# A change to a kernel

A Trainium2 kernel in Tile for eight cores. Each change is traced through the code before it is run; then its result is given, and at the end why.

## The inputs

From the reference program:

~~~python
kernel_name = 'mk_conv_preact_d2_conv_nchw384_25aa02'
def setup_float32(seed: int = 0):
    np.random.seed(seed)
    _w = jnp.asarray
    def _rec_inputs():
        import jax
        import jax.numpy as jnp
        _gk = jax.random.key(0)
        x = -0.0001538 + 1 * jax.random.normal(jax.random.fold_in(_gk, 1), (4, 384, 64, 64), jnp.float32)
        return x
    x = _rec_inputs()
    def _L0_conv_setup():
        import jax, jax.numpy as jnp
        import numpy as np
        DIM = 384
        D_STATE = 16
        D_CONV = 4
        EXPAND = 2
        D_INNER = EXPAND * DIM
        DT_RANK = DIM // 16
        B_SZ, H_SP, W_SP = (4, 64, 64)
        def _silu(v):
            return v * jax.nn.sigmoid(v)
        key = jax.random.key(0)
        ks = jax.random.split(key, 12)
        s = lambda k, shape, scale: jax.random.normal(k, shape, dtype=jnp.float32) * scale
        x = jax.random.normal(ks[0], (B_SZ, DIM, H_SP, W_SP), dtype=jnp.float32)
        inputs = {'x': x, 'ln_w': jnp.ones((DIM,), jnp.float32), 'ln_b': jnp.zeros((DIM,), jnp.float32), 'in_proj_w': s(ks[1], (2 * D_INNER, DIM), DIM ** (-0.5)), 'conv_w': s(ks[2], (D_INNER, 1, D_CONV), D_CONV ** (-0.5)), 'conv_b': s(ks[3], (D_INNER,), 0.02), 'x_proj_w': s(ks[4], (DT_RANK + 2 * D_STATE, D_INNER), D_INNER ** (-0.5)), 'dt_w': s(ks[5], (D_INNER, DT_RANK), DT_RANK ** (-0.5)), 'dt_b': s(ks[6], (D_INNER,), 0.5) - 4.0, 'A_log': jnp.log(jnp.broadcast_to(jnp.arange(1, D_STATE + 1, dtype=jnp.float32), (D_INNER, D_STATE))), 'D': jnp.ones((D_INNER,), jnp.float32), 'out_proj_w': s(ks[7], (DIM, D_INNER), D_INNER ** (-0.5))}
        return inputs
    _L0_conv_all = _L0_conv_setup()
    _L0_conv_in = {k: v for k, v in _L0_conv_all.items() if k in ('ln_w', 'ln_b', 'in_proj_w', 'conv_w', 'conv_b', 'x_proj_w', 'dt_w', 'dt_b', 'A_log', 'D', 'out_proj_w', )}
    del _L0_conv_all
    def _L1_conv_setup():
        import jax, jax.numpy as jnp
        import numpy as np
        K, P, S, HEADS = (3, 1, 2, 12)
        key = jax.random.key(0)
        ks = jax.random.split(key, 6)
        B, C, H, W = (8, 384, 64, 64)
        k4h = K ** 4 * HEADS
        return {'x': jax.random.normal(ks[0], (B, C, H, W), jnp.float32), 'attn_w': jax.random.normal(ks[1], (k4h, C), jnp.float32) * 0.02, 'attn_b': jnp.zeros((k4h,), jnp.float32), 'conv_w': jax.random.normal(ks[2], (K * K * C, C), jnp.float32) * np.sqrt(2.0 / (K * K * C)), 'proj_w': jax.random.normal(ks[3], (C, C), jnp.float32) * 0.02, 'proj_b': jnp.zeros((C,), jnp.float32)}
    _L1_conv_all = _L1_conv_setup()
    _L1_conv_in = {k: v for k, v in _L1_conv_all.items() if k in ('attn_w', 'attn_b', 'conv_w', 'proj_w', 'proj_b', )}
    del _L1_conv_all
    return {
        "x": x,
        "L0_conv_ln_w": _L0_conv_in["ln_w"],
        "L0_conv_ln_b": _L0_conv_in["ln_b"],
        "L0_conv_in_proj_w": _L0_conv_in["in_proj_w"],
        "L0_conv_conv_w": _L0_conv_in["conv_w"],
        "L0_conv_conv_b": _L0_conv_in["conv_b"],
        "L0_conv_x_proj_w": _L0_conv_in["x_proj_w"],
        "L0_conv_dt_w": _L0_conv_in["dt_w"],
        "L0_conv_dt_b": _L0_conv_in["dt_b"],
        "L0_conv_A_log": _L0_conv_in["A_log"],
        "L0_conv_D": _L0_conv_in["D"],
        "L0_conv_out_proj_w": _L0_conv_in["out_proj_w"],
        "L1_conv_attn_w": _L1_conv_in["attn_w"],
        "L1_conv_attn_b": _L1_conv_in["attn_b"],
        "L1_conv_conv_w": _L1_conv_in["conv_w"],
        "L1_conv_proj_w": _L1_conv_in["proj_w"],
        "L1_conv_proj_b": _L1_conv_in["proj_b"],
    }
def setup_inputs():
    return {k: jnp.asarray(v).astype(jnp.bfloat16) for k, v in setup_float32(0).items()}
~~~

## The kernel

This version passes the check below. Parts that the changes do not touch are left out, as marked.

~~~python
import numpy as np
import concourse.bass as bass
from concourse import mybir
from concourse.replica_groups import get_cc_xor_peer_info
BF = mybir.dt.bfloat16
F32 = mybir.dt.float32
ALU = mybir.AluOpType
ACT = mybir.ActivationFunctionType
AX = mybir.AxisListType
ET = mybir.EngineType
T = 512
NCH = 8
NS = 16
# ... lines 14 to 28 left out
def kernel(tc, ins, outs):
# ... lines 30 to 32 left out
    V, S, G, PE = nc.vector, nc.scalar, nc.gpsimd, nc.tensor
# ... lines 34 to 44 left out
    R_d = [nc.dram_tensor(f"red{k}", [128, 8, 3 * T], BF, kind="Internal") for k in range(NCH)]
    D_d = [nc.dram_tensor(f"bdiag{h}", [128, 4, 128, 8], BF, kind="Internal") for h in range(2)]
    X_d = [nc.dram_tensor(f"xdbl{k}", [56, 8, T], BF, kind="Internal") for k in range(NCH)]
    C_d = [nc.dram_tensor(f"cst{k}", [NS, T], BF, kind="Internal") for k in range(NCH)]
# ... lines 49 to 56 left out
    at_d = nc.dram_tensor("at_d", [544, 9, 108], BF, kind="Internal")
    X1_d = nc.dram_tensor("x1pad", [384, 68 * 64], BF, kind="Internal")
    with tc.sbuf_pool(name="keep", bufs=1) as keep:
        ident = keep.tile([128, 128], BF, name="ident")
        ones_row = keep.tile([1, 128], BF, name="ones_row")
        V.memset(ones_row[:], 1.0)
        onesm = keep.tile([128, 128], BF, name="onesm")
        V.memset(onesm[:], 1.0)
        onesf = keep.tile([128, 128], F32, name="onesf")
        V.memset(onesf[:], 1.0)
        gmask = keep.tile([128, 3, 384], BF, name="gmask")
        flags = keep.tile([128, 4], F32, name="flags")
        hbuf = keep.tile([128, 48, 512], BF, name="hbuf")
        hflat = hbuf[:].rearrange("p a f -> p (a f)")
        convT = hflat[:, 0:10368].rearrange("p (t k o) -> p t k o", t=3, k=9)
        attnT = hflat[:, 10752:13668].rearrange("p (t o) -> p t o", t=3)
        projT = hflat[:, 13668:14820].rearrange("p (t o) -> p t o", t=3)
        xf = hflat[:, 14848:21568].rearrange("p (t r w) -> p t r w", t=3, r=35)
        attnb = keep.tile([1, 972], BF, name="attnb")
        projb32 = keep.tile([128, 3], F32, name="projb32")
        imask = keep.tile([128, GP], F32, name="imask")
        e2 = keep.tile([128, 3, 2, NCH], F32, name="e2")
        s2 = keep.tile([128, 3], F32, name="s2")
        b2 = keep.tile([128, 3], F32, name="b2")
        def gn_sums(pool, psum, e, nq, tag):
            es = pool.tile([128, 3, 2, 3, nq], BF, name=f"es_{tag}")
            er = pool.tile([128, 3, 2, nq], F32, name=f"er_{tag}")
            V.tensor_copy(es[:, :, :, 0, :], e)
            V.tensor_tensor(er[:], e, es[:, :, :, 0, :], ALU.subtract)
            V.tensor_copy(es[:, :, :, 1, :], er[:])
            V.tensor_tensor(es[:, :, :, 2, :], er[:], es[:, :, :, 1, :], ALU.subtract)
            gp = psum.tile([128, 512], F32, name="m")
            w = 6 * nq
            for ct in range(3):
                kts = [kt for kt in range(3) if abs(kt - ct) < 2]
                for kt in kts:
                    PE.matmul(gp[:, w * ct:w * ct + w], gmask[:, kt, 128 * ct:128 * ct + 128],
                              es[:, kt].rearrange("p a s b -> p (a s b)"), start=(kt == kts[0]), stop=(kt == kts[-1]))
            return gp
        def gn_coeffs(pool, gp, nq, inv, s, b, tag):
            g = pool.tile([128, 3, 2], F32, name=f"g_{tag}")
            V.tensor_reduce(g[:], gp[:, 0:18 * nq].rearrange("p (c a b) -> p c a b", c=3, a=2), axis=AX.X, op=ALU.add)
            V.tensor_scalar(g[:], g[:], inv, None, ALU.mult)
            var = pool.tile([128, 3], F32, name=f"var_{tag}")
# ... lines 101 to 108 stand in the diff
            inT = mw.tile([128, 3, 768], BF, name="inT")
            wb = mw.tile([128, 6], F32, name="wb")
            xpT = mw.tile([128, 3, 56], BF, name="xpT")
            dtT = mw.tile([24, 384], BF, name="dtT")
            outT = mw.tile([128, 3, 384], BF, name="outT")
            cdiag = mw.tile([128, 3, 4, 128], BF, name="cdiag")
            convb = mw.tile([128, 3], F32, name="convb")
            dtb = mw.tile([128, 3], F32, name="dtb")
            aneg = mw.tile([128, 3, NS], F32, name="aneg")
# ... lines 118 to 123 stand in the diff
            bsum = mw.tile([128, 2], F32, name="bsum")
            hs = [[hbuf[:, 3 * n + j, :] for n in range(NS)] for j in range(3)]
            xall = hbuf[:, 0:24, :].rearrange("p (c q) f -> p c (q f)", c=3)
            xsq = hbuf[:, 24:48, :].rearrange("p (c q) f -> p c (q f)", c=3)
            lnsum = mw.tile([128, 2, 32], F32, name="lnsum")
            lnvar = mw.tile([128, 32], F32, name="lnvar")
            state = [dict() for _ in range(NCH)]
            LNE = 12
            def ln_sums(lp, tb0, tb1, o):
                for tb in range(tb0, tb1):
                    sl = slice(128 * tb, 128 * tb + 128)
                    for kt in range(3):
                        PE.matmul(lp[:, o:o + 4], xall[:, kt, sl], coef[:, kt, 0:2, :].rearrange("p a b -> p (a b)"),
                                  start=(kt == 0), stop=(kt == 2))
                    for kt in range(3):
                        PE.matmul(lp[:, o + 4:o + 6], xsq[:, kt, sl], coef[:, kt, 2, :], start=(kt == 0), stop=(kt == 2))
                    o += 6
            def ln_rest(lp, tb0, tb1):
                n = tb1 - tb0
                v = lp[:, 0:6 * n].rearrange("p (t c) -> p t c", c=6)
                m_, q_, w_ = lnsum[:, 0, tb0:tb1], lnsum[:, 1, tb0:tb1], lnvar[:, tb0:tb1]
                V.tensor_reduce(m_, v[:, :, 0:2], axis=AX.X, op=ALU.add)
                V.tensor_reduce(q_, v[:, :, 2:6], axis=AX.X, op=ALU.add)
                V.tensor_scalar(m_, m_, bsum[:, 0:1], 1.0 / 384.0, ALU.add, ALU.mult)
                V.tensor_scalar(q_, q_, bsum[:, 1:2], 1.0 / 384.0, ALU.add, ALU.mult)
# ... lines 149 to 157 stand in the diff
                cwn = pw.tile([128, 3, 4], BF, name="cwn")
                cbn = pw.tile([128, 3], BF, name="cbn")
                lnw = pw.tile([128, 3], BF, name="lnw")
                lnb = pw.tile([128, 3], BF, name="lnb")
                dtn = pw.tile([128, 3, 24], BF, name="dtn")
                dtbn = pw.tile([128, 3], BF, name="dtbn")
                aln = pw.tile([128, 3, NS], BF, name="aln")
                dn = pw.tile([128, 3], BF, name="dn")
                on = pw.tile([128, 3, 384], BF, name="on")
# ... lines 167 to 170 left out
                S.dma_start(out=ident[:], in_=ident_d[:, :])
# ... lines 172 to 180 left out
                S.dma_start(out=lnw[:], in_=ins["L0_conv_ln_w"].rearrange("(t p) -> p t", p=128))
                S.dma_start(out=lnb[:], in_=ins["L0_conv_ln_b"].rearrange("(t p) -> p t", p=128))
# ... lines 183 to 191 left out
                sync.dma_start(out=flags[:], in_=flag_d[bass.ds(hb, 1), :, :].rearrange("a p f -> p (a f)"))
                def in_weights():
# ... lines 194 to 197 left out
                    for ct in range(3):
                        tp = pps.tile([128, 1024], BF, name="m")
                        for et in range(6):
                            PE.transpose(tp[:, 128 * et:128 * et + 128], wn[:, et, 128 * ct:128 * ct + 128], ident[:])
                        V.tensor_copy(wT[:, ct, :], tp[:, 0:768])
                        V.tensor_scalar(wS[:, ct, :], wT[:, ct, :], lnw32[:, ct:ct + 1], None, ALU.mult)
                    wbp = pps.tile([128, 512], F32, name="m")
                    for et in range(6):
                        for ct in range(3):
                            PE.matmul(wbp[:, et:et + 1], wT[:, ct, 128 * et:128 * et + 128], lnb[:, ct:ct + 1],
                                      start=(ct == 0), stop=(ct == 2))
                    V.tensor_copy(wb[:], wbp[:, 0:6])
                    for e0 in range(0, 768, 384):
                        cm = pps.tile([128, 512], F32, name="m")
                        for ct in range(3):
                            PE.matmul(cm[:, 0:384], onesm[:], wS[:, ct, e0:e0 + 384], start=(ct == 0), stop=(ct == 2))
                        for ct in range(3):
                            V.scalar_tensor_tensor(inT[:, ct, e0:e0 + 384], cm[:, 0:384], -1.0 / 384.0, wS[:, ct, e0:e0 + 384],
                                                   ALU.mult, ALU.add)
                st1 = pw.tile([128, 3, 2, 2], F32, name="st1")
                junk = pw.tile([128, 2048], BF, name="junk")
                for i, (ct, q) in enumerate(pieces_):
                    sl = slice(2048 * q, 2048 * q + 2048)
                    V.tensor_scalar(junk[:], xall[:, ct, sl], 1.0, 0.0, ALU.mult, ALU.add, accum_out=st1[:, ct, 0, q:q + 1])
                    S.activation(xsq[:, ct, sl], xall[:, ct, sl], ACT.Square, accum_out=st1[:, ct, 1, q:q + 1])
                    if i == 1:
                        in_weights()
                gn_coeffs(pw, gn_sums(pw, pps, st1[:], 2, "l0"), 2, 1.0 / (12 * 4096), sb1[:, 0:3], sb1[:, 3:6], "l0")
                cf = pw.tile([128, 3, 3], F32, name="cf")
                V.tensor_copy(cf[:, :, 0], sb1[:, 0:3])
                V.scalar_tensor_tensor(cf[:, :, 1], sb1[:, 0:3], 2.0, sb1[:, 3:6], ALU.mult, ALU.mult)
                V.tensor_tensor(cf[:, :, 2], sb1[:, 0:3], sb1[:, 0:3], ALU.mult)
# ... lines 230 to 233 left out
                V.tensor_tensor(bb[:, :, 1], sb1[:, 3:6], sb1[:, 3:6], ALU.mult)
                bp_ = pps.tile([128, 512], F32, name="m")
                for ct in range(3):
                    PE.matmul(bp_[:, 0:2], onesf[:], bb[:, ct, :], start=(ct == 0), stop=(ct == 2))
                V.tensor_copy(bsum[:], bp_[:, 0:2])
                lp0 = pps.tile([128, 512], F32, name="m")
                ln_sums(lp0, 0, 4, 0)
                ln_rest(lp0, 0, 4)
                state[0]["xr"] = ma.tile([128, 3, T], BF, name="xr", bufs=1)
                for ct in range(3):
# ... lines 244 to 249 stand in the diff
                V.tensor_copy(xpT[:], tp[:, 0:192].rearrange("p (a b) -> p a b", b=64)[:, :, 0:56])
                cw32 = pw.tile([128, 3, 4], F32, name="cw32")
                V.tensor_copy(cw32[:], cwn[:])
                V.tensor_copy(convb[:], cbn[:])
                V.tensor_copy(dtb[:], dtbn[:])
                for i in range(3):
                    for k in range(4):
                        G.tensor_scalar(cdiag[:, i, k, :], ident[:], cw32[:, i, k:k + 1], None, ALU.mult)
                tp = pps.tile([128, 1024], BF, name="m")
                for j in range(3):
                    PE.transpose(tp[0:24, 128 * j:128 * j + 128], dtn[:, j, :], ident[:])
                V.tensor_copy(dtT[:], tp[0:24, 0:384])
                S.activation(aneg[:], aln[:], ACT.Exp)
                V.tensor_scalar(aneg[:], aneg[:], -1.0, None, ALU.mult)
# ... lines 264 to 273 left out
                for j in range(3):
                    G.tensor_scalar(ddiag[:, j, :], ident[:], d32[:, j:j + 1], None, ALU.mult)
                for j in range(3):
                    tp = pps.tile([128, 1024], BF, name="m")
                    for ct in range(3):
                        PE.transpose(tp[:, 128 * ct:128 * ct + 128], on[:, ct, 128 * j:128 * j + 128], ident[:])
                    S.copy(outT[:, j, :], tp[:, 0:384])
            with (
                tc.sbuf_pool(name="ms", bufs=1) as ms,
                tc.psum_pool(name="psb", bufs=3) as psb,
                tc.psum_pool(name="psy", bufs=1) as psy,
            ):
# ... lines 286 to 289 left out
                xbt = mw.tile([128, 3, T + 4], BF, name="xbt")
                V.memset(xbt[:], 0.0)
                later = []
# ... lines 293 to 312 left out
                def weight_piece():
                    if loaded:
                        t, rows, dst, scale = loaded.pop(0)
                        tp = psm.tile([128, 1024], BF, name="m")
                        for ct in range(3):
                            PE.transpose(tp[:, 128 * ct:128 * ct + rows], t[0:rows, 128 * ct:128 * ct + 128], ident[0:rows, 0:rows])
                        def evac():
                            w = ma.tile([128, 3, 128], BF, name="wst")
                            S.mul(w[:, :, 0:rows], tp[:, 0:384].rearrange("p (a b) -> p a b", b=128)[:, :, 0:rows], scale)
                            sync.dma_start(out=dst, in_=w[:, :, 0:rows])
                        later.append(evac)
                    weight_load()
                def carry(kc, g0, g1):
                    V.tensor_tensor(state[kc]["cy"][:, g0:g1], state[kc]["a0"][:].rearrange("p n j -> p (n j)")[:, g0:g1],
                                    hbuf[:, g0:g1, T - 1], ALU.mult)
                def load_xo(kc):
                    if kc < NCH:
                        state[kc]["xo"] = ma.tile([128, 3, T], BF, name="xo", bufs=3)
                        sync.dma_start(out=state[kc]["xo"][:], in_=xin[:, :, T * kc:T * kc + T].rearrange("t p f -> p t f"))
                def feed(kc):
                    d = state[kc]
                    items = []
                    def load():
# ... lines 336 to 338 left out
                        if kc:
                            d["xr"] = ma.tile([128, 3, T], BF, name="xr", bufs=1)
                        rp = psm.tile([128, 512], F32, name="m")
                        for tb in range(4):
                            col = 4 * kc + tb
                            PE.matmul(rp[:, 128 * tb:128 * tb + 128], rstd[:, col:col + 1].to_broadcast([128, 128]), ident[:],
                                      start=True, stop=True)
                        def evac():
                            d["rb"] = ma.tile([128, T], BF, name="rb", bufs=1)
                            S.copy(d["rb"][:], rp[:])
                        later.append(evac)
                    items.append((0, load))
                    def norm():
                        V.tensor_tensor(d["xr"][:], d["xr"][:], d["rb"][:].unsqueeze(1).to_broadcast([128, 3, T]), ALU.mult)
                    def scaled(ct):
                        S.activation(d["xr"][:, ct, :], d["xo"][:, ct, :], ACT.Identity, scale=sb1[:, ct:ct + 1], bias=sb1[:, 3 + ct:4 + ct])
                    for ct in range(3):
                        if kc:
# ... lines 357 to 361 left out
                    def inp(i):
                        p = psm.tile([128, 512], F32, name="m")
                        for ct in range(3):
                            PE.matmul(p[:], inT[:, ct, 128 * i:128 * i + 128], d["xr"][:, ct, :], start=(ct == 0), stop=(ct == 2))
                        return p
                    def inproj(i):
                        p = inp(i)
                        later.append(lambda: S.activation(xbt[:, i, 4:T + 4], p[:], ACT.Identity, bias=wb[:, i:i + 1]))
                    for i in range(3):
                        items.append((8 + 2 * i, lambda i=i: inproj(i)))
                    def conv(i):
                        p = psm.tile([128, 512], F32, name="m")
                        for kk in range(4):
                            PE.matmul(p[:], cdiag[:, i, kk, :], xbt[:, i, 1 + kk:1 + kk + T], start=(kk == 0), stop=(kk == 3))
                        def evac():
                            if i == 0:
                                d["xc"] = ma.tile([128, 3, T], BF, name="xc")
                            S.activation(d["xc"][:, i, :], p[:], ACT.Silu, bias=convb[:, i:i + 1])
                        later.append(evac)
# ... lines 381 to 383 left out
                    def gate(j):
                        p = inp(3 + j)
                        def evac():
                            d["sz"][j] = ma.tile([128, T], BF, name=f"sz{j}")
                            S.activation(d["sz"][j][:], p[:], ACT.Silu, bias=wb[:, 3 + j:4 + j])
                        later.append(evac)
                    for j in range(3):
                        items.append(((17, 19, 21)[j], lambda j=j: gate(j)))
                    def xproj():
                        p = psm.tile([128, 512], F32, name="m")
                        for i in range(3):
                            PE.matmul(p[0:56, :], xpT[:, i, :], d["xc"][:, i, :], start=(i == 0), stop=(i == 2))
                        def evac():
                            d["xd"] = ma.tile([56, T], BF, name="xd")
                            S.copy(d["xd"][:], p[0:56, :])
                        later.append(evac)
                    items.append((18, xproj))
                    def xswap():
                        inc = pc.remote_dma_broadcast_einops(
                            X_d[kc][:, :, :], d["xd"][:], remote_sem=pc.sems[NCH + kc], repeat="R p f -> S p R f")
                        pc.wait_inc(pc.sems[NCH + kc], inc, acquire=[X_d[kc][:, :, :]])
                        d["xq"] = ma.tile([56, T], BF, name="xq", bufs=1)
                        sync.dma_start(out=d["xq"][:], in_=X_d[kc][:, bass.ds((pid // 2) * 2 + (1 - hb), 1), :].rearrange("p a f -> p (a f)"))
                    items.append((20, xswap))
                    def xsum():
                        V.tensor_tensor(d["xd"][:], d["xd"][:], d["xq"][:], ALU.add)
                        sync.dma_start(out=C_d[kc][:, :], in_=d["xd"][40:56, :])
                    items.append((29, xsum))
                    def btrans():
                        bp = psm.tile([128, 1024], BF, name="m")
                        for tb in range(4):
                            PE.transpose(bp[:, 64 * tb:64 * tb + 56], d["xd"][:, 128 * tb:128 * tb + 128], ident[0:56, 0:56])
                        def evac():
                            bt = ma.tile([128, 4, NS], BF, name="bt")
                            S.copy(bt[:], bp[:, 0:256].rearrange("p (a b) -> p a b", b=64)[:, :, 24:40])
                            d["cb"], d["D"] = [], []
# ... lines 420 to 428 stand in the diff
                                    sync.dma_start(out=cb[:], in_=C_d[kc][4 * c2:4 * c2 + 4, :].unsqueeze(0).to_broadcast([128, 4, T]))
                                    d["cb"].append(cb)
                        later.append(evac)
                    items.append((30, btrans))
                    def delta(j):
                        p = psm.tile([128, 512], F32, name="m")
                        PE.matmul(p[:], dtT[:, 128 * j:128 * j + 128], d["xd"][0:24, :], start=True, stop=True)
                        def evac():
                            if j == 0:
                                d["dt"] = ma.tile([128, 3, T], BF, name="dt")
                            S.activation(d["dt"][:, j, :], p[:], ACT.Softplus, bias=dtb[:, j:j + 1])
                        later.append(evac)
                    for j in range(3):
                        items.append(((32, 33, 36)[j], lambda j=j: delta(j)))
                    def mulu():
                        d["u"] = ma.tile([128, 3, T], BF, name="u", bufs=1)
                        V.tensor_tensor(d["u"][:], d["dt"][:], d["xc"][:], ALU.mult)
                    items.append((39, mulu))
                    def decay():
                        d["a0"] = ma.tile([128, NS, 3], F32, name="a0")
                        V.tensor_tensor(d["a0"][:], anegT[:], d["dt"][:, :, 0].unsqueeze(1).to_broadcast([128, NS, 3]), ALU.mult)
                        later.append(lambda: S.activation(d["a0"][:], d["a0"][:], ACT.Exp))
                        d["cy"] = ma.tile([128, 48], BF, name="cy")
                    if kc:
                        items.append((40, decay))
                        items.append((44, lambda: carry(kc, 0, 24)))
                    def utrans(tb):
                        if tb == 0:
                            d["uT"] = ma.tile([128, 4, 384], BF, name="uT")
                        tp = psm.tile([128, 1024], BF, name="m")
                        for a in range(2):
# ... lines 460 to 466 stand in the diff
                        items.append((0, weight_load))
                    if kc:
                        items.append((22, lambda: load_xo(kc + 1)))
                    if kc >= 1:
                        for s in (4, 24, 26, 28, 45, 47):
                            items.append((s, weight_piece))
                    return items
                def finish(k):
                    d = state[k]
                    d["yg"] = [None] * 3
                    items = []
                    def gated(j):
                        d["yg"][j] = ms.tile([128, T], BF, name=f"yg{j}")
                        V.tensor_tensor(d["yg"][j][:], d["y"][j][:], d["sz"][j][:], ALU.mult)
                    for j in range(3):
                        items.append((j + 3, lambda j=j: gated(j)))
                    def outproj(ct):
                        if ct == 0:
                            d["po"] = ms.tile([128, 3, T], BF, name="po")
                        p = psm.tile([128, 512], F32, name="m")
                        for j in range(3):
                            PE.matmul(p[:], outT[:, j, 128 * ct:128 * ct + 128], d["yg"][j][:], start=(j == 0), stop=False)
                        PE.matmul(p[:], fident[:], d["xo"][:, ct, :], start=False, stop=True)
                        later.append(lambda: S.copy(d["po"][:, ct, :], p[:]))
# ... lines 491 to 493 left out
                    def exchange():
                        inc = pc.remote_dma_broadcast_einops(
                            R_d[k][:, :, :], d["po"][:].rearrange("p t f -> p (t f)"),
                            remote_sem=pc.sems[k], repeat="R p f -> S p R f")
                        pc.wait_inc(pc.sems[k], inc, acquire=[R_d[k][:, :, :]])
                        d["xs"] = ms.tile([128, 3, T], BF, name="xs")
                        sync.dma_start(out=d["xs"][:], in_=R_d[k][:, bass.ds((pid // 2) * 2 + (1 - hb), 1), :].rearrange("p a (t f) -> p (a t) f", t=3))
                    items.append((11, exchange))
                    def combine(ct):
                        G.tensor_tensor(d["xs"][:, ct, :], d["xs"][:, ct, :], d["po"][:, ct, :], ALU.add)
# ... lines 504 to 508 left out
                    def stats(ct):
                        S.activation(d["po"][:, ct, :], d["xs"][:, ct, :], ACT.Square, accum_out=e2[:, ct, 1, k:k + 1])
                        S.activation(d["po"][:, ct, :], d["xs"][:, ct, :], ACT.Identity, accum_out=e2[:, ct, 0, k:k + 1])
# ... lines 512 to 514 left out
                NG = SL * NCH
                at_, bt_, hct = {}, {}, {}
                def loc(g):
                    s = g % SL
                    return state[g // SL], g // SL, s // 3, s % 3
                def emit_exp(g):
                    d, k, n, j = loc(g)
                    a = ms.tile([128, T], F32, name="a", bufs=LA + 1)
                    S.activation(a[:], d["dt"][:, j, :], ACT.Exp, scale=aneg[:, j, n:n + 1])
                    at_[g] = a
                def emit_b(g):
# ... lines 526 to 528 left out
                    bp = psb.tile([128, 512], F32, name="b")
                    tbs = (0, 1, 2, 3) if g % SL - 2 in BUSY else (0, 0, 1, 2, 3)
                    for i, tb in enumerate(tbs):
                        PE.matmul(bp[:, 128 * tb:128 * tb + 128], d["uT"][:, tb, 128 * j:128 * j + 128],
                                  d["D"][n // 8][:, tb, :, n % 8], start=True, stop=(k == 0 or i != len(tbs) - 4))
                        if k and i == len(tbs) - 4:
                            PE.matmul(bp[:, 0:1], ident[:], d["cy"][:, 3 * n + j:3 * n + j + 1], start=False, stop=True)
                    bt_[g] = bp
                def emit_scan(g):
                    d, k, n, j = loc(g)
                    h = hs[j][n]
                    V.tensor_tensor_scan(h, at_.pop(g)[:], bt_.pop(g)[:], 0.0, ALU.mult, ALU.add)
                    hc = ms.tile([128, T], BF, name="hc", bufs=6)
                    (V if g in (NG - 1, NG - 3, NG - 5) else G).tensor_tensor(hc[:], h, d["cb"][n // 4][:, n % 4, :], ALU.mult)
                    hct[g] = hc
                def emit_y(g):
# ... lines 545 to 547 left out
                    if n == 0:
                        d.setdefault("y", [None] * 3)[j] = psy.tile([128, 512], F32, name=f"y{j}")
                        PE.matmul(d["y"][j][:], ddiag[:, j, :], d["xc"][:, j, :], start=True, stop=False)
                    PE.matmul(d["y"][j][:], ident[:], hct.pop(g)[:], start=False, stop=(n == NS - 1))
                def flush():
                    todo = list(later)
                    later.clear()
                    for f in todo:
                        f()
                pr7 = ms.tile([128, 3, T], BF, name="pr7")
                def preload(s):
# ... lines 559 to 562 left out
                    if s == 35:
                        sync.dma_start(out=attnT, in_=attnT_d[:, :, :])
                        sync.dma_start(out=projT, in_=projT_d[:, :, :])
                        ab = ma.tile([128, 4, 384], BF, name="uT")
                        abf = ab[0:1].rearrange("p a b -> p (a b)")
                        sync.dma_start(out=abf[:, 0:972], in_=ins["L1_conv_attn_b"].rearrange("(o f) -> o f", o=1))
                        pb = ma.tile([128, NS, 3], BF, name="pb", bufs=1)
                        sync.dma_start(out=pb[:, 0, :], in_=ins["L1_conv_proj_b"].rearrange("(t p) -> p t", p=128))
                        sync.dma_start(out=imask[:], in_=imask_d[:, :])
                        state[7]["ab"] = abf, pb
                        state[7]["xe"] = ma.tile([128, 3, T], BF, name="xr", bufs=1)
                        sync.dma_start(out=state[7]["xe"][:], in_=x1v[:, :, 25 * 64:33 * 64])
                    if s == 42:
# ... lines 576 to 583 stand in the diff
                                           in_=x1v[:, :, bass.ds(hb * 2048 + 64 * r0, 64 * (r1 - r0))])
                def last_outproj():
                    d = state[NCH - 1]
                    d["po"] = ms.tile([128, 3, T], BF, name="po")
                    ps = [psm.tile([128, 512], F32, name="m") for _ in range(2)]
                    for ct in range(2):
                        PE.matmul(ps[ct][:], fident[:], d["xo"][:, ct, :], start=True, stop=False)
# ... lines 591 to 593 left out
                    for j in range(3):
                        emit_y(NG - 3 + j)
                        yg.append(ms.tile([128, T], BF, name=f"yg{j}"))
                        V.tensor_tensor(yg[j][:], d["y"][j][:], d["sz"][j][:], ALU.mult)
                        if j == 1:
                            ps.append(psb.tile([128, 512], F32, name="b"))
                            PE.matmul(ps[2][:], fident[:], d["xo"][:, 2, :], start=True, stop=False)
                            for ct in range(3):
                                PE.matmul(ps[ct][:], outT[:, 0, 128 * ct:128 * ct + 128], yg[0][:], start=False, stop=False)
                            for ct in range(3):
# ... lines 604 to 611 stand in the diff
                def last_exchange():
                    d = state[NCH - 1]
                    total = None
                    for arm in tc.SwitchCoreId([ET.Pool], n=128):
                        peer = get_cc_xor_peer_info(arm.logical, 1)
                        n = bin(peer.peer_dma_mask).count("1")
                        assert total in (None, n)
                        total = n
                        pc.remote_dma(pr7[:].rearrange("p t f -> p (t f)"), d["po"][:].rearrange("p t f -> p (t f)"),
                                      remote_sem=pc.sems[NCH - 1], pid=peer.peer_pid, routing_id=peer.peer_routing_id,
# ... lines 622 to 648 stand in the diff
                            for _, g_ in gates:
# ... lines 650 to 657 stand in the diff
                    emit_b(0)
                    emit_b(1)
                    quiet = set(range(14, 23)) | {33, 34, 35, 36, 37}
                    for k in range(NCH):
                        items = (finish(k - 1) if k else []) + (feed(k + 1) if k + 1 < NCH else [])
                        for s in range(SL):
                            g = SL * k + s
                            want = min(g + LA, NG - 1)
                            if s in quiet and k + 1 < NCH:
                                want = min(want, g)
                            flush()
                            for _ in range(2):
                                if exp_next <= want:
                                    emit_exp(exp_next)
                                    exp_next += 1
# ... lines 673 to 678 left out
                            if k == NCH - 1:
# ... lines 680 to 684 left out
        ):
# ... lines 686 to 689 left out
            G.memset(xkr[0][:, :, :, 0], 0.0)
            def frame(part):
                spans, a0, a1 = ((((0, 0, 5), (1, 0, 4)), 0, 4), (((0, 5, 18), (1, 4, 17)), 4, 17))[part]
                for ct in range(3):
                    for pr, q0, q1 in spans:
                        src = xf[:, ct, 2 * q0 + pr:2 * q1 + pr - 1:2, :]
                        o = 18 * pr
                        V.tensor_scalar(xkr[1][:, ct, o + q0:o + q1, :], src[:, :, 0:63:2], s2[:, ct:ct + 1], b2[:, ct:ct + 1],
                                        ALU.mult, ALU.add)
                        S.activation(xkr[2][:, ct, o + q0:o + q1, :], src[:, :, 1:64:2], ACT.Identity,
                                     scale=s2[:, ct:ct + 1], bias=b2[:, ct:ct + 1])
                if part == 0:
                    for kj in (1, 2):
                        V.tensor_scalar(xkr[kj][:, :, 0, :], xkr[kj][:, :, 0, :], flags[:, 1:2], None, ALU.mult)
                for pr, q0, q1 in spans:
                    o = 18 * pr
                    (G if part else V).tensor_copy(xkr[0][:, :, o + q0:o + q1, 1:32], xkr[2][:, :, o + q0:o + q1, 0:31])
                w0, w1 = 32 * a0, 32 * a1
                tt = lwk.tile([128, GP, 5, 108], BF, name="bd", bufs=1)[:].rearrange("p a b c -> p (a b c)")
                t1, t2 = (tt[:, 1248 * i:1248 * i + 1248].rearrange("p (t f) -> p t f", t=3) for i in range(2))
                V.tensor_tensor(t1[:, :, 0:w1 - w0], xk[1][:, :, 576 + w0:576 + w1], xk[1][:, :, 32 + w0:32 + w1], ALU.add)
                V.tensor_tensor(t2[:, :, 0:w1 - w0], xk[2][:, :, 576 + w0:576 + w1], xk[2][:, :, 32 + w0:32 + w1], ALU.add)
                V.tensor_tensor(pooled[:, :, a0:a1, :].rearrange("p t r w -> p t (r w)"), t1[:, :, 0:w1 - w0], t2[:, :, 0:w1 - w0], ALU.add)
# ... lines 713 to 718 left out
            ):
                scale = float(32 ** -0.5)
                def vconv(tl):
                    r0, nr = 4 * tl, (4 if tl < 4 else 1)
                    m = 32 * nr
                    for ki in range(3):
                        vt = lwk.tile([128, 3, 384], BF, name="vt", bufs=3)
                        for kj in range(3):
                            p = psv.tile([128, 512], F32, name="v")
                            o_ = 32 * (18 * (ki % 2) + r0 + ki // 2)
                            for ct in range(3):
                                PE.matmul(p[0:m, 0:384], xk[kj][:, ct, o_:o_ + m], convT[:, ct, 3 * ki + kj, :],
# ... lines 731 to 733 left out
                            else:
                                S.copy(vt[0:m, kj, :], p[0:m, 0:384])
# ... lines 736 to 774 left out
                def mix(tl, vg, ag):
                    np_all = 128 if tl < 4 else 32
                    for g0_ in range(0, -(-np_all // GP), 5):
# ... lines 778 to 780 left out
                        for i in range(GP):
                            if i % 4 == 3:
                                S.activation(bd[0:9 * GP, i, 0:w, :], ag[0:9 * GP, g0_:g1_, :], ACT.Copy, scale=imask[0:9 * GP, i:i + 1])
                            else:
                                V.tensor_scalar(bd[0:9 * GP, i, 0:w, :], ag[0:9 * GP, g0_:g1_, :], imask[0:9 * GP, i:i + 1], None, ALU.mult)
                        for gg in range(g0_, g1_):
# ... lines 787 to 789 left out
                            for h in range(HEADS):
                                hr = 32 * (h % 4)
                                PE.matmul(op[hr:hr + 32, h // 4, 0:9 * np_], vg[0:9 * np_, gg, 32 * h:32 * h + 32],
# ... lines 793 to 795 left out
                            S.copy(o_all[:, :, :, g0:g0 + np_], src)
                def fold(p, ot, taps):
                    first = True
                    for n_, (ki, i0, ni, y0) in enumerate(taps):
                        for kj in (1, 2, 0):
                            for ct in range(3):
# ... lines 802 to 810 left out
                                PE.matmul(dst, projT[:, ct, 128 * ot:128 * ot + 128], rhs, start=first,
                                          stop=(n_ == len(taps) - 1 and (kj, ct) == (0, 2)), skip_group_check=True)
                                first = False
                def project(rb):
# ... lines 815 to 822 left out
                    for ot in range(3):
                        p = psq.tile([128, 8, 64], F32, name="q")
                        fold(p, ot, taps)
                        V.scalar_tensor_tensor(fin[:, ot, 64 * y:512], p[:, y:8, :].rearrange("p r w -> p (r w)"), projb32[:, ot:ot + 1],
                                               xf[:, ot, 8 * rb + y:8 * rb + 8, :].rearrange("p r w -> p (r w)"), ALU.add, ALU.add)
                    return gat
                def project_last():
                    gat = lwk.tile([128, 8, 192], BF, name="gatl", bufs=1)
                    for ot in range(3):
                        p = psq.tile([128, 8, 64], F32, name="q")
                        fold(p, ot, [(2, 15, 1, 0), (0, 16, 1, 0)])
                        V.scalar_tensor_tensor(gat[:, 0, 64 * ot:64 * ot + 64], p[:, 0, :], projb32[:, ot:ot + 1], xf[:, ot, 32, :],
                                               ALU.add, ALU.add)
                    return gat
                held = []
                def store(eng, gat, w, w0, y0, y1, t0, t1):
                    for b in range(4):
                        src = gat[:, 2 * b:2 * b + 2, :].rearrange("p a (t f) -> p a t f", t=3)
                        dst = out[b].rearrange("(t p) (a h) w -> t p a (h w)", p=128, a=2)
                        for t_ in range(t0, t1):
                            eng.dma_start(out=dst[t_, :, :, 64 * y0:64 * y1], in_=src[:, :, t_, w0:w])
                def gather(*pieces, last=False):
                    shared = [gat[:, 1:8, w * t0:w * t1] for gat, w, w0, y0, y1, t0, t1 in pieces]
                    n = len(pieces)
                    with tc.collective(replica_groups=[list(range(8))], shared_outs=shared, sems=n + 1) as cc:
                        passed = cc.remote_sem_update_broadcast(cc.sems[n]).ins
                        for arm in tc.SwitchCoreId([ET.Pool, ET.SP] if last else [ET.Pool], n=128):
# ... lines 850 to 857 left out
                            for it in held:
                                store(sync if last else G, *it)
                            total = sum(bin(get_cc_xor_peer_info(arm.logical + q, q).peer_dma_mask).count("1") for q in range(1, 8))
                            for k, it in enumerate(pieces):
                                cc.wait_inc(cc.sems[k], total, acquire=[shared[k]])
                                if last:
# ... lines 864 to 870 stand in the diff
                pend = [regroup(0)]
                attn(1)
                vconv(1)
                pend.append(regroup(1))
                for tl in range(5):
                    mix(tl, *pend[tl])
                    if tl < 3:
# ... lines 878 to 886 left out
~~~

## The check

Each version is built for the chip and then run in the instruction-level simulator with its race detector on. The run must end, and the outputs must be finite and agree with the reference within bounds. A version can fail by a data race, a semaphore race, a deadlock, NaN or inf, wrong values, a read of memory that it has not written, or a refusal by the build. The simulator fills memory that was never written with NaN and refuses most reads of bytes that still belong to an earlier tile. Tile gives a tile its slot at its first write; tiles of one tag take their slots in the order in which the code first writes them, while other ready work may be reordered; a deadlock over slots is found when the kernel is built.

## Change 1, to the kernel above

~~~diff
--- before.py
+++ after.py
@@ -101,8 +101,7 @@
             V.tensor_tensor(var[:], g[:, :, 0], g[:, :, 0], ALU.mult)
             V.tensor_tensor(var[:], g[:, :, 1], var[:], ALU.subtract)
             V.tensor_scalar(var[:], var[:], 0.0, 1e-5, ALU.max, ALU.add)
-            S.activation(var[:], var[:], ACT.Sqrt)
-            V.reciprocal(s, var[:])
+            G.tensor_scalar(s, var[:], -0.5, None, ALU.pow)
             V.scalar_tensor_tensor(b, g[:, :, 0], -1.0, s, ALU.mult, ALU.mult)
         with tc.sbuf_pool(name="mw", bufs=1) as mw, tc.sbuf_pool(name="ma", bufs=2) as ma, \
                 tc.psum_pool(name="psm", bufs=2) as psm:
@@ -118,6 +117,7 @@
             anegT = mw.tile([128, NS, 3], F32, name="anegT")
             ddiag = mw.tile([128, 3, 128], BF, name="ddiag")
             fident = mw.tile([128, 128], BF, name="fident")
+            fident1 = mw.tile([128, 128], BF, name="fident1")
             sb1 = mw.tile([128, 6], F32, name="sb1")
             rstd = mw.tile([128, 32], BF, name="rstd")
             coef = mw.tile([128, 3, 3, 2], BF, name="coef")
@@ -149,9 +149,7 @@
                 V.tensor_tensor(w_, m_, m_, ALU.mult)
                 V.tensor_tensor(w_, q_, w_, ALU.subtract)
                 V.tensor_scalar(w_, w_, 0.0, 1e-5, ALU.max, ALU.add)
-                S.activation(w_, w_, ACT.Sqrt)
-                V.reciprocal(w_, w_)
-                V.tensor_copy(rstd[:, tb0:tb1], w_)
+                G.tensor_scalar(rstd[:, tb0:tb1], w_, -0.5, None, ALU.pow)
             with tc.sbuf_pool(name="pw", bufs=1) as pw, tc.psum_pool(name="pps", bufs=4) as pps:
                 wn = pw.tile([128, 6, 384], BF, name="wn")
                 xpn = pw.tile([56, 384], BF, name="xpn")
@@ -244,6 +242,7 @@
                     S.activation(state[0]["xr"][:, ct, :], xall[:, ct, 0:T], ACT.Identity, scale=sb1[:, ct:ct + 1],
                                  bias=sb1[:, 3 + ct:4 + ct])
                 G.tensor_scalar(fident[:], ident[:], flags[:, 0:1], None, ALU.mult)
+                G.tensor_scalar(fident1[:], ident[:], flags[:, 1:2], None, ALU.mult)
                 tp = pps.tile([128, 1024], BF, name="m")
                 for i in range(3):
                     PE.transpose(tp[:, 64 * i:64 * i + 56], xpn[:, 128 * i:128 * i + 128], ident[0:56, 0:56])
@@ -420,9 +419,14 @@
                             for h in range(2):
                                 v = D_d[h][:, :, :, :]
                                 diag = bass.AP(tensor=v.tensor, offset=0, ap=[[4104, 128], [1024, 4], [1, 8]])
-                                sync.dma_start(out=diag, in_=bt[:, :, 8 * h:8 * h + 8])
                                 D = ma.tile([128, 4, 128, 8], BF, name="D", bufs=3)
-                                sync.dma_start(out=D[:], in_=v)
+                                if kc == 0 and h == 0:
+                                    for eng, tb in ((G, 2), (V, 0)):
+                                        eng.tensor_tensor(D[:, tb:tb + 2], ident[:].unsqueeze(1).unsqueeze(3).to_broadcast([128, 2, 128, 8]),
+                                                          bt[:, tb:tb + 2, 0:8].unsqueeze(2).to_broadcast([128, 2, 128, 8]), ALU.mult)
+                                else:
+                                    sync.dma_start(out=diag, in_=bt[:, :, 8 * h:8 * h + 8])
+                                    sync.dma_start(out=D[:], in_=v)
                                 d["D"].append(D)
                                 for c2 in (2 * h, 2 * h + 1):
                                     cb = ma.tile([128, 4, T], BF, name="cb", bufs=5)
@@ -460,7 +464,8 @@
                             for j in range(3):
                                 PE.transpose(tp[:, 384 * a + 128 * j:384 * a + 128 * j + 128],
                                              d["u"][:, j, 128 * (tb + a):128 * (tb + a) + 128], ident[:])
-                        later.append(lambda: S.copy(d["uT"][:, tb:tb + 2, :].rearrange("p a b -> p (a b)"), tp[:, 0:768]))
+                        copy = V.tensor_copy if kc == 0 and tb else S.copy
+                        later.append(lambda: copy(d["uT"][:, tb:tb + 2, :].rearrange("p a b -> p (a b)"), tp[:, 0:768]))
                     items.append((41, lambda: utrans(0)))
                     items.append((43, lambda: utrans(2)))
                     if kc == 1:
@@ -576,8 +581,6 @@
                         abf, pb = state[7]["ab"]
                         S.copy(attnb[:].rearrange("o (q h) -> o q h", q=9), abf[:, 0:972].rearrange("o (h q) -> o q h", q=9))
                         V.tensor_copy(projb32[:], pb[:, 0, :])
-                        later.append(lambda: S.mul(state[7]["xe"][:].rearrange("p t f -> p (t f)"),
-                                                   state[7]["xe"][:].rearrange("p t f -> p (t f)"), flags[:, 0:1]))
                     if s == 47:
                         for r0, r1 in ((0, 25), (33, 35)):
                             sync.dma_start(out=xf[:, :, r0:r1, :].rearrange("p t r w -> p t (r w)"),
@@ -604,8 +607,6 @@
                                 PE.matmul(ps[ct][:], outT[:, 1, 128 * ct:128 * ct + 128], yg[1][:], start=False, stop=False)
                     for ct in range(3):
                         PE.matmul(ps[ct][:], outT[:, 2, 128 * ct:128 * ct + 128], yg[2][:], start=False, stop=True)
-                    dummy = ms.tile([128, 1], F32, name="dummy")
-                    S.activation(dummy[:], onesf[:, 0:1], ACT.Sqrt)
                     S.copy(d["po"][:, 0, :], ps[0][:])
                     V.tensor_copy(d["po"][:, 1, :], ps[1][:])
                     S.copy(d["po"][:, 2, :], ps[2][:])
@@ -622,27 +623,32 @@
                                       dma_engine_mask=peer.peer_dma_mask)
                     pc.wait_inc(pc.sems[NCH - 1], total, acquire=[pr7[:]])
                     po = d["po"]
-                    for ct in range(3):
-                        V.scalar_tensor_tensor(po[:, ct, :], po[:, ct, :], 1.0, pr7[:, ct, :], ALU.mult, ALU.add,
-                                               accum_out=e2[:, ct, 0, NCH - 1:NCH])
-                        S.activation(pr7[:, ct, :], po[:, ct, :], ACT.Square, accum_out=e2[:, ct, 1, NCH - 1:NCH])
-                    gp = gn_sums(ms, psm, e2[:], NCH, "l1")
-                    for ct in range(3):
-                        V.scalar_tensor_tensor(xf[:, ct, 25:33, :].rearrange("p r w -> p (r w)"), po[:, ct, :], flags[:, 1:2],
-                                               d["xe"][:, ct, :], ALU.mult, ALU.add)
-                    gn_coeffs(ms, gp, NCH, 1.0 / (12 * 4096), s2[:], b2[:], "l1")
+                    with tc.manual_schedule(engines={ET.Activation, ET.PE, ET.DVE}):
+                        fp = [psb.tile([128, 512], F32, name="b") for _ in range(3)]
+                        for ct in range(3):
+                            PE.matmul(fp[ct][:], fident[:], d["xe"][:, ct, :], start=True, stop=False)
+                        for ct in range(3):
+                            V.scalar_tensor_tensor(po[:, ct, :], po[:, ct, :], 1.0, pr7[:, ct, :], ALU.mult, ALU.add,
+                                                   accum_out=e2[:, ct, 0, NCH - 1:NCH])
+                            S.activation(pr7[:, ct, :], po[:, ct, :], ACT.Square, accum_out=e2[:, ct, 1, NCH - 1:NCH])
+                            PE.matmul(fp[ct][:], fident1[:], po[:, ct, :], start=False, stop=True)
+                        gp = gn_sums(ms, psm, e2[:], NCH, "l1")
+                        for ct in range(3):
+                            S.copy(xf[:, ct, 25:33, :].rearrange("p r w -> p (r w)"), fp[ct][:])
+                        gn_coeffs(ms, gp, NCH, 1.0 / (12 * 4096), s2[:], b2[:], "l1")
                 with tc.collective(replica_groups=[list(range(8))], shared_outs=[r_[:, :, :] for r_ in R_d[0:7] + X_d] + [pr7[:]], sems=2 * NCH) as pc:
                   with tc.manual_schedule(engines={ET.Activation, ET.PE, ET.DVE, ET.Pool}):
                     first = feed(0)
                     gates = [it for it in first if it[0] in (17, 19, 21)]
                     first = [it for it in first if it[0] not in (17, 19, 21)]
+                    exp_next = 0
                     for s, f in first:
                         f()
                         if s == 0:
                             warm = psb.tile([128, 512], F32, name="b")
                             lp1 = psy.tile([128, 512], F32, name="y2")
                             ln_sums(lp1, 4, LNE, 0)
-                            for _ in range(3):
+                            for _ in range(1):
                                 PE.matmul(warm[:], ident[:], xall[:, 0, 0:T], start=True, stop=True)
                         flush()
                         if s == 20:
@@ -650,8 +656,12 @@
                                 g_()
                                 flush()
                             ln_sums(lp1, LNE, 32, 6 * (LNE - 4))
+                        if s == 36:
+                            while exp_next < 3:
+                                emit_exp(exp_next)
+                                exp_next += 1
+                        if s == 39:
                             ln_rest(lp1, 4, 32)
-                    exp_next = 0
                     while exp_next < LA:
                         emit_exp(exp_next)
                         exp_next += 1
@@ -864,7 +874,8 @@
                                     store(sync, *it)
                         cc.wait_inc(cc.sems[n], passed.remote_sem_inc(), acquire=shared)
                     held[:] = pieces[-1:]
-                frame(0)
+                with tc.manual_schedule(engines={ET.Activation, ET.DVE}):
+                    frame(0)
                 attn(0)
                 vconv(0)
                 frame(1)
~~~

### Trace

1. The diff in order, without judgement.
- `gn_coeffs`: ACT Sqrt plus V reciprocal become `G.tensor_scalar(s, var[:], -0.5, None, ALU.pow)`.
- `mw` gains `fident1` [128,128] BF, 256 bytes per partition.
- `ln_rest`: Sqrt, reciprocal and copy become one G pow into `rstd` (BF).
- `fident1` is written from `ident` and `flags[:, 1:2]`.
- `btrans`: for `kc == 0, h == 0`, `D` is built by G and V instead of going through `D_d[0]`.
- `utrans`: the second copy of chunk 0 moves to V.
- `preload`: the in-place `S.mul` of `xe` is removed.
- `last_outproj`: the dummy Sqrt is removed.
- `last_exchange`: a manual block; three `psb` tiles `fp` form the residual mix; ACT copies them into `xf`.
- Start-up: one warm matmul instead of three; three exps at s 36; `ln_rest(lp1, 4, 32)` at s 39; `exp_next = 0` earlier.
- `frame(0)`: placed in a manual block for ACT and DVE.

2. Pow. `V.tensor_scalar(var[:], var[:], 0.0, 1e-5, ALU.max, ALU.add)` makes the base at least 1e-5, so the power is at most about 316 and finite. 1/sqrt(v) equals v^-0.5. Operands are `var`, `sb1`, `s2`, `lnvar` and `rstd`, all SBUF tiles. The Trainium skill denies GpSimd any PSUM operand; `gp` and `lp` are still read by `V.tensor_reduce` only. It does not say whether GpSimd accepts `pow`, which leaves a small build risk. V reads `s` in the next line; the tile dependency orders G before V.

3. `rstd` before its readers. `ln_rest(lp0, 0, 4)` writes columns 0..3 for `load` of chunk 0 (`col = 4*kc + tb`, 0..3). Columns 4..31 come from the moved call. The first reader of column 4 is `load` of `feed(1)`, in the k = 0 main loop, hence after the whole `first` loop. Does any item carry s = 39? `items.append((39, mulu))` is unconditional, so the call is reached. Its inputs in `lp1` are complete by then: the second `ln_sums(lp1, LNE, 32, 6*(LNE-4))` is under `s == 20`, where `xswap` sits. Blocks 4..31 are 28 × 6 = 168 columns, inside one 512-column bank.

4. `lp1` holds `psy` tag `y2` longer, one slot. The next tile of that tag is in `emit_y` at j = 2, n = 0, written after start-up. On V, `ln_rest` precedes every scan, and its inputs need only PE work already issued. No cycle arises. `lnsum` and `lnvar` are in `mw`, not in a closed pool.

5. Early exps. At s = 36 the item is `delta(2)`; its evac goes to `later`, and `flush()` runs before `if s == 36`. So `d["dt"][:, 0..2, :]` are all issued before `emit_exp(0..2)`, which use n = 0 and j = 0, 1, 2. `aneg` was made in the weights section. Tag `a` has `LA + 1` slots; the later `while exp_next < LA` continues at 3, so no g is emitted twice. LA itself is left out, but the main loop's `want = min(g + LA, NG - 1)` goes on from the same counter.

6. Direct `D`. The old diagonal AP has partition step 4104 = 4096 + 8, so element (p, tb, p, n) = `bt[p, tb, n]`. The new product is ident[p, p'] × bt[p, tb, n], the same values, with explicit zeros elsewhere. G writes tb 2..3 and V writes tb 0..1: disjoint, together all four. Shapes are [128,2,128,8] on each operand, i.e. three free dims, all SBUF; `ident` steps (0,1,0) and `bt` steps (16,0,1). This fits the three-dimension `tensor_tensor` patterns the Trainium skill names for the Vector engine. Does chunk 1 suffer from the missing first write of `D_d[0]`? Its diagonal is rewritten at `kc = 1, h = 0`; the off-diagonal zeros never came from that write. The initial zeroing is left out, but it had to be there for the first read of `D_d[0]` before the change and is needed for `D_d[1]` still. Slots: `D` keeps 3 buffers and the same order.

7. Pool order: `xswap` wait at 20, `D` half at 30, pow at 39, then `hc` products. The `D` half needs `bt`, an ACT copy of PE transposes of `xd`; nothing there needs a later Pool instruction.

8. `utrans`. `copy` is local to each call, so the lambda keeps its own choice. For tb = 2 V reads `tp` (bf16 PSUM, 768 of 1024 columns) and writes `uT[:, 2:4]`; ACT writes `uT[:, 0:2]`. On V it follows `mulu`, which feeds the transposes. That is consistent.

9. Residual mix. Old: xf = po × flag1 + (xe × flag0). New: `fident` (ident × flag0) times `xe` with `start=True`, then `fident1` times the summed `po` with `start=False`. The removed `S.mul` is exactly what would have scaled `xe`; no double factor. The identity is symmetric, so the transposed-stationary rule changes nothing. `state[7]["xe"]` is the loaded tile and `d = state[NCH - 1]` finds it.

10. Banks. Each `fp[ct]` is 512 F32 = 2 KiB, its own bank; the three open groups never clear each other's bits. `psb` has 3 slots; the last holders are scan inputs and `ps[2]`, drained by `S.copy(d["po"][:, 2, :], ps[2][:])`. That ACT copy precedes the exchange, so the slots free without help from the new block. `gp` takes a `psm` slot; `ps[0]` and `ps[1]` were drained likewise.

11. Order inside the manual block. V updates `po[ct]`; PE and ACT read it afterwards. ACT's Square overwrites `pr7[ct]` only after V has read it, a tracked dependency. PE: three `xe` products, three `po` products, gn sums. ACT: three Squares, three copies. V: sums, then coefficients waiting on G, which is outside the block and depends only on `var`. No backward edge exists. Is the block nested in the larger manual one? The call site is left out; nothing printed shows a refusal.

12. `xf` rows 25..32 are now written by ACT; the DMAs write rows 0..24 and 33..34, disjoint. Overlap with old `h` slices goes through the `hbuf` tile's tracking. `frame(0)` has part 0, so its copies use V; each V read of `xkr[2]` follows ACT's write in code order. Its scratch `tt` is first written by V there.

13. Space. `fident1` adds 256 bytes in `mw`, and the dummy leaves `ms`. The pool total cannot be formed from the printed lines. The removed Sqrt and warm matmuls supplied no later input.

14. Weighing. No certain fault was found. The riskiest new access is the three-bank `fp` group, closed by the `S.copy` out of `ps[2]` and by the one-bank-per-tile shape. What remains are build risks: `pow` on GpSimd, 256 bytes, block nesting. The forecast is a pass.

Verdict before the run: it passes the check (chance of passing: 79 in 100).

### Result

The version was refused by the build.

~~~text
AssertionError: tensor_scalar on nc.gpsimd: op0=pow and op1=bypass must each be one of bypass, add, subtract, mult, max, min, is_equal, is_gt, is_ge, is_le, is_lt, the Pool engine's TENSOR_SCALAR op set (neuron-cc: NCC_IXCG966 "Instruction engine check failed (Pool)"; a bit-vector op pair is a Vector-engine-only form there, NCC_IBIR766). not_equal and the bit-vector ops run on nc.vector.tensor_scalar; divide, pow, mod and abs_max on neither engine's tensor_scalar
~~~

## Trying a fix

The build refuses op0=pow, op1=bypass: pow is outside the Pool TENSOR_SCALAR set, and the message also bars it from the Vector engine's tensor_scalar. Step 2 left pow on GpSimd as a small build risk. The change set it off with `G.tensor_scalar(s, var[:], -0.5, None, ALU.pow)` in `gn_coeffs`; `ln_rest` holds the same form, writing `rstd[:, tb0:tb1]`. Changing G to V would therefore fail too. A repair must supply v^-0.5 from permitted operations at both places. The kernel's own ACT Sqrt followed by V reciprocal does so, with the final copy converting `w_` to the BF `rstd`. These two lines are the fault, so only they return to the old form; the moved calls, direct `D` and residual matmuls stay.

~~~diff
--- before.py
+++ after.py
@@ -102,5 +102,6 @@
             V.tensor_tensor(var[:], g[:, :, 1], var[:], ALU.subtract)
             V.tensor_scalar(var[:], var[:], 0.0, 1e-5, ALU.max, ALU.add)
-            G.tensor_scalar(s, var[:], -0.5, None, ALU.pow)
+            S.activation(var[:], var[:], ACT.Sqrt)
+            V.reciprocal(s, var[:])
             V.scalar_tensor_tensor(b, g[:, :, 0], -1.0, s, ALU.mult, ALU.mult)
         with tc.sbuf_pool(name="mw", bufs=1) as mw, tc.sbuf_pool(name="ma", bufs=2) as ma, \
@@ -150,5 +151,7 @@
                 V.tensor_tensor(w_, q_, w_, ALU.subtract)
                 V.tensor_scalar(w_, w_, 0.0, 1e-5, ALU.max, ALU.add)
-                G.tensor_scalar(rstd[:, tb0:tb1], w_, -0.5, None, ALU.pow)
+                S.activation(w_, w_, ACT.Sqrt)
+                V.reciprocal(w_, w_)
+                V.tensor_copy(rstd[:, tb0:tb1], w_)
             with tc.sbuf_pool(name="pw", bufs=1) as pw, tc.psum_pool(name="pps", bufs=4) as pps:
                 wn = pw.tile([128, 6, 384], BF, name="wn")
~~~

No pow remains in the printed lines, and both replacements ran in the passing kernel. In the manual blocks ACT reaches Sqrt after exps or `fp` copies that need no later V result, so V waiting for Sqrt closes no cycle. No tile or space is added. The remaining risk is a fault hidden by the early refusal: the nested manual block, the 256 bytes of `fident1`, or the broadcast product for `D`. A pass is likely. Chance of passing: 85 in 100.

The patched version passed the check.

The run confirms that the version builds and passes the check once both `pow` calls are gone; it was not run on a chip. Which call the build refused first is not shown, and neither replacement was tested alone. The patch cures the fault and gives up the move of the power off ACT, so Sqrt and `V.reciprocal` return. The forecast's "nested manual block" was a guess, since the call site is left out.

## Why change 1 failed

The deciding rule is the builder's, and it is known here from the refusal itself: a `tensor_scalar` may use only the ALU operations allowed for its engine. The empty second operation was legal, so the power alone broke the rule. Before the change these places had no power operation at all: ACT took the square root and the Vector engine took its reciprocal. The call in `gn_coeffs` is likely the one refused, since its "l0" use comes before `ln_rest(lp0, 0, 4)` in the code.

On a chip. The build refuses this version, so no program exists and nothing reaches a chip.

The trace in hindsight. Step 2 went wrong. It found the right instruction and asked the right question, then left the operation as "a small build risk". An open question was treated as near permission, and step 14 again listed `pow` on GpSimd as a remaining risk under a forecast of a pass.

The printed code gave grounds for more weight. Every printed `G.tensor_scalar` that already passed uses `ALU.mult`, as in `cdiag`, `ddiag` and `fident`; `pow` appears in no printed line of the kernel before the change. By the printed lines it was thus a new pairing of operation, instruction and engine, met on every build. The list itself is a rule of the builder and is not printed before the message.

Step 7 puts the `xswap` wait into Pool's order. That is false, though it did not decide the result: `pc.wait_inc` as written there runs no instruction and holds no engine; this core's later accesses to the acquired `X_d[kc]` wait for the count.

The patched version keeps the `fp` group, the direct `D` and the moved `ln_rest`, which step 14 did not fault.

To carry over. When a change moves arithmetic to GpSimd's `tensor_scalar`, check the ALU operation against that instruction's own set on that engine: `pow` is refused there, and by the same message moving the call to the Vector engine's `tensor_scalar` is no way out.
